# A change to a kernel

A Trainium2 kernel in raw Bass. Each change is traced through the code before it is run; then its result is given, and at the end why.

## The inputs

The reference program's inputs, by name, type and shape:

~~~text
x: float32 [16, 256, 256]
ctx_1024: float32 [16, 256, 256]
L0_attn_w_qkv: float32 [256, 768]
L0_attn_w_o: float32 [256, 256]
L0_xattn_Wq: float32 [256, 256]
L0_xattn_bq: float32 [256]
L0_xattn_Wk: float32 [256, 256]
L0_xattn_bk: float32 [256]
L0_xattn_Wv: float32 [256, 256]
L0_xattn_bv: float32 [256]
L0_xattn_Wo: float32 [256, 256]
L0_xattn_bo: float32 [256]
L0_ffn_w_gate: int32 [768, 256]
L0_ffn_w_up: int32 [768, 256]
L0_ffn_w_down: int32 [256, 768]
~~~

## The kernel

This version passes the check below. Parts that the changes do not touch are left out, as marked.

~~~python
from contextlib import ExitStack
import concourse.bass as bass
from concourse import mybir
P = 128
SEQS, SEQ, D = 16, 256, 256
HEADS, HD = 16, 16
HIDDEN = 768
TT = SEQ // P
DK = D // P
HK = HIDDEN // P
PAIRS = HEADS // 2
SLOT = P // 2
TERMS = 3 * HD
VW = 32
VSTEP = 20
VCOLS = HEADS * VSTEP + VW - VSTEP
EPS = 1e-5
MASKED = -1e30
# ... lines 19 to 21 left out
WEIGHTS = ["sq", "sk", "sv", "so", "cq", "ck", "cv", "co"]
BUFFERS = ("s0", "s1", "c0", "c1")
BLOCKS = {"q": ("hi", "hi", "lo"), "k": ("lo", "hi", "hi")}
BANKS = 3
# ... lines 26 to 31 stand in the diff
WEIGH_AT = {"s": (3, 4, 7, 9), "c": (3, 4, 7, 8)}
PLACES = {
    ("split", "x"): ("s", -12.55), ("project", "sq"): ("s", -10.2), ("project", "sk"): ("s", -5.1), ("value", "sv"): ("s", -2.3),
    ("maxima", "s"): ("s", 7.8), ("normalise", "s", 0): ("s", 20.5), ("normalise", "s", 1): ("s", 20.51), ("turn", "s"): ("s", 21.5),
# ... lines 36 to 42 left out
ELSEWHERE = {
    ("split", "x"): {0: -4.6, 1: -7.55, 2: -8.5, 12: -13.6, 15: -6.6}, ("project", "sq"): {0: -2.3, 1: -5.3, 2: -6.3, 15: -4.5},
    ("project", "sk"): {0: -1.3, 1: -3.3, 2: -4.3, 15: -3.3}, ("value", "sv"): {0: -0.3, 1: -3.3, 15: -2.2},
    ("transpose", "x1"): {0: 24.65, 1: 24.65, 15: 24.65}, ("project", "cq"): {0: 25.7, 1: 25.7, 14: 28.9, 15: 25.7},
    ("transpose", "x2"): {13: 26.65, 14: 26.65, 15: 24.65}, ("gate", "", 0): {13: 28.7, 14: 27.7, 15: 24.7},
    ("up", "", 0): {12: 30.8, 13: 28.75, 14: 27.75, 15: 24.72}, ("gate", "", 1): {12: 30.85, 13: 29.7, 14: 28.7, 15: 24.75},
    ("up", "", 1): {0: 31.55, 13: 29.75, 14: 28.75, 15: 25.75}, ("gate", "", 2): {12: 32.6, 13: 30.7, 14: 29.7, 15: 25.8},
# ... lines 50 to 55 stand in the diff
        at.append((t, len(at), step))
# ... lines 57 to 62 stand in the diff
                put(t0 + pair + 0.1, "scores", kind, n, pair)
                put(t0 + LAG + pair + 0.2, "exps", kind, n, pair)
                if kind == "s":
                    put(t0 + pair + 0.3, "mask", kind, n, pair)
            for w in range(4):
                put(t0 + LAG + WEIGH_AT[kind][w], "weigh", kind, n, w)
    for place, (kind, offset) in PLACES.items():
# ... lines 70 to 80 stand in the diff
STAGE = {(kind, n): stage_of(kind, n) for kind in "sc" for n in range(SEQS)}
BUFFER = {(kind, n): kind + str(n % 2) for kind, n in STAGE}
BUFFER["s", 2], BUFFER["c", SEQS - 2], BUFFER["c", SEQS - 1] = "c1", "s0", "s1"
IN_ORDER = sorted(STAGE, key=STAGE.get)
USED_BEFORE = {}
for at, stage in enumerate(IN_ORDER):
    USED_BEFORE[stage] = next((other for other in reversed(IN_ORDER[:at]) if BUFFER[other] == BUFFER[stage]), None)
def signals(step):
    kind, what, n, i = step
    out = {}
    if kind in BANKED:
        out["made"] = 1
        out[drained_by(step)] = 1
    if kind in ("transpose", "project", "turn", "gate"):
# ... lines 95 to 110 stand in the diff
            out["masked"] = 1
    if kind == "weigh":
        out["summed"] = out["unweighed"] = 1
    if kind == "split":
        out["split"] = 1
        out["loaded_" + what] = 16
    if kind == "norm":
        out["stats"] = out["normed"] = 1
        if what == "y":
            out[f"stored{n % ROWS}"] = 16
        if what == "s":
            out[f"loaded_rows{n % ROWS}"] = 16
    if (kind, what) == ("transpose", "x1"):
        out["residual"] = 1
# ... lines 125 to 153 stand in the diff
    stack = ExitStack()
    with stack:
        def sb(name, shape, dt=f32):
            return stack.enter_context(nc.sbuf_tensor(name, shape, dt))
# ... lines 158 to 161 left out
        ident = sb("ident", [P, P])
# ... lines 163 to 165 left out
        b_vo = sb("b_vo", [P, 2, D])
        half = sb("half", [P, 2])
        stacks = {w + b: sb(f"stack_{w}{b}", [P, PAIRS, SEQ], f32r) for b in BUFFERS for w in "qk"}
        values = {b: sb("values_" + b, [P, TT, VCOLS]) for b in BUFFERS}
        landed = {w: sb("landed_" + w, [P, DK, SEQ]) for w in ("x", "ctx")}
        t_hi = {w: sb("t_hi_" + w, [P, DK, SEQ], f32r) for w in ("x", "ctx", "x1", "x2")}
        t_lo = {w: sb("t_lo_" + w, [P, DK, SEQ], f32r) for w in ("x", "ctx", "x1", "x2")}
        rows = [sb(f"rows{b}", [P, TT, D]) for b in range(ROWS)]
        p_hi = [sb(f"p_hi{b}", [P, 2, SEQ], f32r) for b in range(2)]
        p_lo = [sb(f"p_lo{b}", [P, 2, SEQ], f32r) for b in range(2)]
        probs = sb("probs", [P, PROBS, 2, 2 * SEQ])
        o_un = sb("o_un", [P, 4, SEQ])
        o_tok = sb("o_tok", [P, TT, D])
# ... lines 179 to 185 stand in the diff
        h_lo = sb("h_lo", [P, HK, SEQ], f32r)
        tanh = sb("tanh", [P, 2, SEQ])
        hidden = [sb(f"hidden{b}", [P, 2, SEQ]) for b in range(2)]
        bn = sb("bn", [P, 2, 6])
# ... lines 190 to 205 stand in the diff
        def flat(t):
            return t[:].rearrange("p a b c -> p (a b c)") if len(t.shape) == 4 else t[:].rearrange("p a b -> p (a b)")
        w_hi2, w_lo2 = flat(w_hi), flat(w_lo)
        WCOLS = DK * D
        flat_probs = flat(probs)
# ... lines 211 to 223 stand in the diff
        def token_rows(dram, n):
            return dram.rearrange("(n t p) d -> n p t d", t=TT, p=P)[n]
        def bank_of(step):
# ... lines 227 to 270 stand in the diff
                        row = s * SLOT + TERMS
                        sp.dma_start(stacks["q" + BUFFER[what, n]][row:row + 1, :, :].bitcast(f32),
                                     max_t[s * PAIRS:(s + 1) * PAIRS, :].bitcast(f32)).then_inc(sem[f"max_sent{STAGE[what, n] % 2}"], 16)
                if (kind, what) == ("weigh", "s") and i == 0:
# ... lines 275 to 281 stand in the diff
                    sp.dma_start(token_rows(out, n), rows[n % ROWS][:]).then_inc(sem[f"stored{n % ROWS}"], 16)
            for b in range(ROWS):
                sp.wait_ge(sem[f"stored{b}"], TOTAL[f"stored{b}"])
        @block.tensor
        def _(pe):
            def split_matmuls(dst, lhs, rhs):
                terms = [(l, r, k) for k in range(DK) for l, r in ((lhs[0], rhs[0]), (lhs[1], rhs[0]), (lhs[0], rhs[1]))]
# ... lines 289 to 296 stand in the diff
                    if held:
                        pe.wait_ge(sem[drained_by(held)], AFTER[held, drained_by(held)])
                if kind == "transpose":
                    pe.wait_ge(sem["normed"], AFTER[("norm", {"x1": "s", "x2": "c"}[what], n, 0), "normed"])
                    for k in range(DK):
                        for tt in range(TT):
                            last = nc.tensor.transpose(two(bank)[:, k, tt * P:(tt + 1) * P],
                                                       rows[n % ROWS][:, tt, k * P:(k + 1) * P], ident[:])
                    last.then_inc(sem["made"], 1)
                if kind in ("project", "value"):
                    src = {"s": "x", "c": "ctx"}[what[0]] if what != "cq" else "x1"
                    if src == "x1":
                        pe.wait_ge(sem["drained"], AFTER[("transpose", "x1", n, 0), "drained"])
# ... lines 310 to 316 stand in the diff
                        if kind == "project":
                            last = split_matmuls(two(bank)[:, m, :],
                                                 [lambda k, w_=w_: w_[:, w, k, cols] for w_ in (w_hi, w_lo)],
                                                 [lambda k, t_=t_: t_[src][:, k, :] for t_ in (t_hi, t_lo)])
                        else:
                            last = split_matmuls(two(bank)[:, m, :],
                                                 [lambda k, t_=t_: t_[src][:, k, cols] for t_ in (t_hi, t_lo)],
                                                 [lambda k, w_=w_: w_[:, w, k, :] for w_ in (w_hi, w_lo)])
                    last.then_inc(sem["made"], 1)
                if kind in ("scores", "exps"):
                    q, k = (stacks[w + BUFFER[what, n]] for w in "qk")
                if kind == "scores":
                    if i == 0:
# ... lines 330 to 354 stand in the diff
                if kind == "exps":
# ... lines 356 to 368 stand in the diff
                    v = values[BUFFER[what, n]]
                    if i == 0:
                        made = ("value", what + "v", n, 0)
                        pe.wait_ge(sem[drained_by(made)], AFTER[made, drained_by(made)])
                    ready = "masked" if what == "s" else "exps"
                    pe.wait_ge(sem[ready], AFTER[("exps", what, n, 2 * i + 1), ready])
                    if AHEAD[step, "unweighed"]:
                        pe.wait_ge(sem["unweighed"], AHEAD[step, "unweighed"])
                    for kt in range(TT):
                        first = P if (kt == 1 and what == "s") else 0
                        for c in range(4):
                            head = 4 * i + c
                            weighed = probs[:, PAIR_AT["exps", what, n, 2 * i + c // 2], c % 2, kt * SEQ:(kt + 1) * SEQ - first]
                            last = nc.tensor.matmul(summed[c * VW:(c + 1) * VW, i % 2, first:SEQ],
                                                    v[:, kt, head * VSTEP:head * VSTEP + VW], weighed,
# ... lines 384 to 397 stand in the diff
                    for g in range(4):
                        last = nc.tensor.transpose(bank[:, g * P:(g + 1) * P], o_un[:, g, i * P:(i + 1) * P], ident[:])
                    last.then_inc(sem["made"], 1)
                if kind == "turn":
                    pe.wait_ge(sem["drained"], AFTER[("normalise", what, n, 1), "drained"])
                    for k in range(DK):
                        for tt in range(TT):
                            last = nc.tensor.transpose(two(bank)[:, k, tt * P:(tt + 1) * P], o_tok[:, tt, k * P:(k + 1) * P], ident[:])
                    last.then_inc(sem["made"], 1)
# ... lines 407 to 413 stand in the diff
                        last = split_matmuls(two(bank)[:, m, :],
                                             [lambda k, t_=t_: t_[:, k, tok] for t_ in (o_hi, o_lo)],
                                             [lambda k, w_=w_: w_[:, w, k, :] for w_ in (w_hi, w_lo)])
                    last.then_inc(sem["made"], 1)
# ... lines 418 to 424 stand in the diff
                            for part in (t_hi["x2"], t_lo["x2"]):
                                last = nc.tensor.matmul(two(bank)[:, c, :], gate_up[:, int(kind == "up"), k, h * P:(h + 1) * P], part[:, k, :],
                                                        start=(k == 0 and part is t_hi["x2"]), stop=(k == DK - 1 and part is t_lo["x2"]))
                    last.then_inc(sem["made"], 1)
                if kind == "down":
                    pe.wait_ge(sem["hidden"], AFTER[("up", "", n, KK - 1), "hidden"])
                    for m in range(TT):
                        tok = slice(m * P, (m + 1) * P)
                        for k in range(HK):
                            for part in (h_hi, h_lo):
                                last = nc.tensor.matmul(two(bank)[:, m, :], part[:, k, tok], down_w[:, k, :],
                                                        start=(k == 0 and part is h_hi), stop=(k == HK - 1 and part is h_lo))
# ... lines 437 to 448 stand in the diff
                    act.wait_ge(sem["made"], AFTER[step, "made"])
                    dst = o_hi if kind == "turn" else t_hi[what]
                    nc.scalar.activation(flat(dst), bank, ACT.Identity).then_inc(sem["high"], 1)
                if kind == "project":
                    place = PLACE[step]
                    act.wait_ge(sem["made"], AFTER[step, "made"])
# ... lines 455 to 458 left out
                    dst = p_hi[place % 2]
                    if what[0] == "s":
                        nc.scalar.activation(flat(dst), bank, ACT.Identity).then_inc(sem["high"], 1)
                    else:
                        first = 0 if what == "cq" else 2
# ... lines 464 to 486 stand in the diff
                    if GATE_AT[step]:
                        before = GATES[GATE_AT[step] - 1]
                        act.wait_ge(sem["drained"], AFTER[before, "drained"])
                    nc.scalar.activation(flat(tanh), bank, ACT.Tanh, scale=0.5 * QSCALE).then_inc(sem["high"], 1)
        @block.vector
        def _(dve):
            own = [0]
            def settle(ins):
# ... lines 495 to 511 stand in the diff
                    bank = bank_of(step)
                if kind in ("transpose", "turn"):
                    dve.wait_ge(sem["high"], AFTER[step, "high"])
                    hi, lo = (o_hi, o_lo) if kind == "turn" else (t_hi[what], t_lo[what])
                    nc.vector.tensor_tensor(flat(lo), bank, flat(hi).bitcast(f32), ALU.subtract).then_inc(sem["drained"], 1)
                if kind == "project":
                    dve.wait_ge(sem["high"], AFTER[step, "high"])
                    hi, lo = p_hi[PLACE[step] % 2], p_lo[PLACE[step] % 2]
                    if what[0] == "s":
                        nc.vector.tensor_tensor(flat(lo), bank, flat(hi).bitcast(f32), ALU.subtract).then_inc(sem["drained"], 1)
                    else:
                        first = 0 if what == "cq" else 2
                        for m in range(2):
                            last = nc.vector.scalar_tensor_tensor(out=lo[:, m, :], in0=two(bank)[:, m, :], scalar=b_qk[:, first + m:first + m + 1],
                                                                  in1=hi[:, m, :].bitcast(f32), op0=ALU.add, op1=ALU.subtract)
                        last.then_inc(sem["drained"], 1)
# ... lines 528 to 534 stand in the diff
                                            b_vo[:, 0, :].rearrange("p (h d) -> p h d", h=HEADS).unsqueeze(1).broadcast_to([P, TT, HEADS, HD]),
                                            ALU.add).then_inc(sem["drained"], 1)
                if (kind, what) == ("scores", "c") or kind == "mask":
# ... lines 538 to 556 stand in the diff
                    settle(nc.vector.reciprocal(inv[:, i, :], heads[:, :, HD]))
                    nc.vector.tensor_tensor(o_tok[:, i, :].rearrange("p (h d) -> p h d", d=HD), heads[:, :, 0:HD],
                                            inv[:, i, :].unsqueeze(2).broadcast_to([P, HEADS, HD]), ALU.mult).then_inc(sem["drained"], 1)
                if kind == "output":
                    mine = rows[n % ROWS]
                    dve.wait_ge(sem["made"], AFTER[step, "made"])
# ... lines 563 to 565 left out
                    else:
                        dve.wait_ge(sem["residual"], AFTER[("transpose", "x1", n, 0), "residual"])
                    nc.vector.tensor_tensor(flat(mine), bank, flat(mine), ALU.add).then_inc(sem["drained"], 1)
                if kind == "gate":
                    at = GATE_AT[step]
                    dve.wait_ge(sem["high"], AFTER[step, "high"])
                    if at >= 2:
                        freed = ("up",) + GATES[at - 2][1:]
                        dve.wait_ge(sem["hidden"], AFTER[freed, "hidden"])
                    nc.vector.scalar_tensor_tensor(out=flat(hidden[at % 2]), in0=flat(tanh), scalar=1.0, in1=bank,
                                                   op0=ALU.add, op1=ALU.mult).then_inc(sem["drained"], 1)
                if kind == "up":
                    gate = ("gate",) + step[1:]
                    mine = flat(hidden[GATE_AT[gate] % 2])
                    dve.wait_ge(sem["made"], AFTER[step, "made"])
                    dve.wait_ge(sem["drained"], AFTER[gate, "drained"])
                    nc.vector.tensor_tensor(mine, bank, mine, ALU.mult).then_inc(sem["drained"], 1)
                if kind == "down":
                    mine = flat(rows[n % ROWS])
                    dve.wait_ge(sem["made"], AFTER[step, "made"])
                    nc.vector.scalar_tensor_tensor(out=mine, in0=bank, scalar=0.5 * QSCALE ** 3, in1=mine,
                                                   op0=ALU.mult, op1=ALU.add).then_inc(sem["drained"], 1)
                if kind == "norm":
                    added = ("down", "", n, 0) if what == "y" else ("output", what, n, 0)
                    dve.wait_ge(sem["drained"], AFTER[added, "drained"])
                    nc.vector.bn_stats(bn[:, 0, :], rows[n % ROWS][:, 0, :])
                    settle(nc.vector.bn_stats(bn[:, 1, :], rows[n % ROWS][:, 1, :]))
                    nc.vector.bn_aggr(moments[what][:, 0, :], bn[:, 0, :])
# ... lines 594 to 625 stand in the diff
                    if n:
                        for reader in READERS[what]:
                            done = reader + (n - 1, 0)
                            pool.wait_ge(sem["made"], AFTER[done, "made"])
# ... lines 630 to 638 stand in the diff
                    nc.gpsimd.affine_select(out=blocks, in_=blocks, compare_op=ALU.is_ge, fill=0.0, base=0,
                                            pattern=[[0, 2], [0, 2], [1, P]], channel_multiplier=-1).then_inc(sem["masked"], 1)
                if kind == "up":
                    gate = ("gate",) + step[1:]
                    mine = flat(hidden[GATE_AT[gate] % 2])
                    hi, lo = (t[:, 2 * i:2 * i + 2, :].rearrange("p a b -> p (a b)") for t in (h_hi, h_lo))
                    pool.wait_ge(sem["drained"], AFTER[step, "drained"])
                    if n:
                        down = ("down", "", n - 1, 0)
                        pool.wait_ge(sem["made"], AFTER[down, "made"])
                    settle(nc.gpsimd.tensor_copy(hi, mine))
                    nc.gpsimd.tensor_tensor(lo, mine, hi.bitcast(f32), ALU.subtract).then_inc(sem["hidden"], 1)
                if kind == "norm":
                    mine, mo = rows[n % ROWS], moments[what]
                    pool.wait_ge(sem["stats"], AFTER[step, "stats"])
# ... lines 654 to 659 left out
                    last.then_inc(sem["normed"], 1)
# ... lines 661 to 664 left out
                    pool.wait_ge(sem["made"], AFTER[step, "made"])
                    nc.gpsimd.tensor_tensor(mine[:], mine[:], b_vo[:, 1, :].unsqueeze(1).broadcast_to([P, TT, D]),
                                            ALU.add).then_inc(sem["residual"], 1)
def _constants():
    import numpy as np
    row = np.arange(P)
    mask = np.where(row[None, :] > row[:, None], MASKED, 0.0).astype(np.float32)
    return np.eye(P, dtype=np.float32), mask
# ... lines 673 to 687 left out
    weights = np.stack([rows(m) for m in mats], 1).reshape(P, -1)
    gate_up = np.stack([rows(a["L0_ffn_w_gate"].T), rows(a["L0_ffn_w_up"].T)], 1).reshape(P, -1)
    down = rows(a["L0_ffn_w_down"].T).reshape(P, -1)
    eye, mask = _constants()
    bias_qk = np.concatenate([by_dimension(a["L0_xattn_b" + n]).reshape(2, P).T for n in "qk"], 1)
    bias_vo = np.broadcast_to(np.stack([a["L0_xattn_bv"], a["L0_xattn_bo"]])[None], (P, 2, D))
# ... lines 694 to 706 left out
~~~

## The check

Each version is built for the chip and then run in the instruction-level simulator with its race detector on. The run must end, and the outputs must be finite and agree with the reference within bounds. A version can fail by a data race, a semaphore race, a deadlock, NaN or inf, wrong values, a read of memory that it has not written, or a refusal by the build. The simulator fills memory that was never written with NaN and refuses most reads of bytes that still belong to an earlier tile.

## Change 1, to the kernel above

~~~diff
--- before.py
+++ after.py
@@ -26,6 +26,8 @@
 PROBS = 3
 ROWS = 5
 KK = HK // 2
+LOTS = 8
+CASTS_AT = 6.4
 LAG = 11
 SELF_AT = {0: 0, 1: 8, 2: 16, **{n: 22 + 16 * (n - 2) for n in range(3, SEQS - 1)}, SEQS - 1: 222}
 CROSS_AT = {**{n: 30 + 16 * n for n in range(SEQS - 4)}, 12: 230, 13: 238, 14: 246, 15: 254}
@@ -50,6 +52,7 @@
     ("up", "", 2): {3: 33.9, 13: 31.75, 14: 29.75, 15: 25.85}, ("down", ""): {1: 35.9, 13: 32.9, 14: 30.9, 15: 26.9},
     ("norm", "y"): {13: 32.95, 14: 30.95, 15: 26.95}, ("split", "ctx"): {12: -10.55, 14: -10.4, 15: -10.6}, ("normalise", "s", 0): {14: 20.4},
 }
+LATER = {"act": {}, "dve": {"transpose": 0.62, "project": 0.62, "turn": 0.62, "gate": 0.62, "up": 0.62}, "pool": {}, "sp": {}}
 def schedule():
     at = []
     def put(t, *step):
@@ -57,6 +60,8 @@
     starts = {"s": SELF_AT, "c": CROSS_AT}
     for order, name in enumerate(WEIGHTS):
         put(-9 + order / 10 if order < 3 else -0.2 + order / 100, "prepare", name, 0, 0)
+    for lot in range(LOTS):
+        put(CASTS_AT + lot / 10, "cast", "", lot, 0)
     for kind in "sc":
         for n, t0 in starts[kind].items():
             for pair in range(PAIRS):
@@ -70,11 +75,17 @@
         for n, t0 in starts[kind].items():
             part = place[2] if len(place) == 3 else 0
             put(t0 + ELSEWHERE.get(place, {}).get(n, offset), place[0], place[1], n, part)
-    return [step for _, _, step in sorted(at)]
-STEPS = schedule()
+    orders = {"pe": [step for _, _, step in sorted(at)]}
+    for engine, later in LATER.items():
+        orders[engine] = [step for _, _, step in sorted((t + later.get(step[0], 0), m, step) for t, m, step in at)]
+    return orders
+ORDERS = schedule()
+STEPS = ORDERS["pe"]
 BANKED = ("maxima", "normalise", "turn", "output", "project", "value", "transpose", "gate", "up", "down")
 def drained_by(step):
     return "drained_act" if step[:2] == ("value", "sv") else "drained"
+def prepared_by(weight):
+    return "prepared" if weight in FIRST_WEIGHTS else "prepared_later"
 def stage_of(kind, n):
     begins = sorted([(t, "s", m) for m, t in SELF_AT.items()] + [(t, "c", m) for m, t in CROSS_AT.items()])
     return [b[1:] for b in begins].index((kind, n))
@@ -95,16 +106,10 @@
         out["high"] = 1
     if kind == "project":
         out["stacked_" + what[1] + BUFFER[what[0], n]] = 96
-    if kind == "scores":
-        out["row_max"] = 1
-        if what == "c":
-            out["scores"] = 1
-    if kind == "mask":
-        out["scores"] = 1
+    if kind == "mask" or (kind, what) == ("scores", "c"):
+        out["scores"] = out["row_max"] = 1
     if kind == "maxima":
         out[f"max_sent{STAGE[what, n] % 2}"] = 32
-        if what == "s":
-            out["gathered"] = 1
     if kind == "exps":
         out["logits"] = out["exps"] = 1
         if what == "s":
@@ -125,29 +130,53 @@
     if kind == "up":
         out["hidden"] = 1
     if kind == "prepare":
-        out["prepared"] = 1
+        out["weight_high"] = 1
+        out["prepared" if what in FIRST_WEIGHTS else "prepared_later"] = 1
+    if kind == "cast":
+        out["ffn_made"] = 1
     return out
+FIRST_WEIGHTS = WEIGHTS[:3]
 NAMES = sorted({name for step in STEPS for name in signals(step)})
+RAISED_BY = {"made": "pe", "scores": "pe", "logits": "pe", "summed": "pe", "high": "act", "exps": "act", "unweighed": "act", "drained_act": "act",
+             "weight_high": "act", "drained": "dve", "row_max": "dve", "stats": "dve", "prepared": "dve", "prepared_later": "pool",
+             "masked": "pool", "split": "pool", "normed": "pool", "residual": "pool", "hidden": "pool", "ffn_made": "pool"}
 def marks():
-    after, ahead, total = {}, {}, {name: 0 for name in NAMES}
-    for step in STEPS:
-        for name in NAMES:
+    after, ahead, total = {}, {}, {}
+    for name in NAMES:
+        total[name] = 0
+        for step in ORDERS[RAISED_BY.get(name, "sp")]:
             ahead[step, name] = total[name]
-        for name, by in signals(step).items():
-            total[name] += by
-            after[step, name] = total[name]
+            by = signals(step).get(name, 0)
+            if by:
+                total[name] += by
+                after[step, name] = total[name]
     return after, ahead, total
 AFTER, AHEAD, TOTAL = marks()
 BANK_OF = {step: i % BANKS for i, step in enumerate(s for s in STEPS if s[0] in BANKED)}
 HELD = [s for s in STEPS if s[0] in BANKED]
 HOLDER = {step: HELD[i - BANKS] if i >= BANKS else None for i, step in enumerate(HELD)}
-ONES = {"ks0": 2, "ks1": 4, "kc1": 6, "kc0": 8, "values": 12}
+ONES = 2 * 16 * len(BUFFERS)
 PROJECTS = [s for s in STEPS if s[0] == "project"]
 PLACE = {step: i for i, step in enumerate(PROJECTS)}
 GATES = [s for s in STEPS if s[0] == "gate"]
 GATE_AT = {step: i for i, step in enumerate(GATES)}
 READERS = {"x": (("project", "sq"), ("project", "sk"), ("value", "sv")), "ctx": (("project", "ck"), ("value", "cv"))}
-PAIR_AT = {step: i % PROBS for i, step in enumerate(s for s in STEPS if s[0] == "exps")}
+EXPS = [s for s in STEPS if s[0] == "exps"]
+PAIR_AT = {step: i % PROBS for i, step in enumerate(EXPS)}
+SCORES = [s for s in STEPS if s[0] == "scores"]
+EARLY = sum(STEPS.index(s) < STEPS.index(EXPS[0]) for s in SCORES)
+LATE = sum(STEPS.index(s) < STEPS.index(SCORES[-1]) for s in EXPS)
+SIDE = {step: i % 2 if i < EARLY else 0 for i, step in enumerate(SCORES)}
+SIDE.update({step: (i - LATE) % 2 if i >= LATE else 1 for i, step in enumerate(EXPS)})
+SIDE_USED = {}
+for at, step in enumerate(SCORES):
+    SIDE_USED[step] = next((other for other in reversed(SCORES[:at]) if SIDE[other] == SIDE[step]), None)
+for at, step in enumerate(EXPS):
+    SIDE_USED[step] = next((other for other in reversed(EXPS[:at]) if SIDE[other] == SIDE[step]), None)
+    if SIDE_USED[step] is None:
+        SIDE_USED[step] = next((other for other in reversed(SCORES) if SIDE[other] == SIDE[step]), None)
+def reduced(scores):
+    return ("mask",) + scores[1:] if scores[1] == "s" else scores
 def decoder_layer(nc, x, xt, ctxt, weights, w_gate_up, w_down, bias_qk, bias_vo, ident_in, mask_in, out):
     f32, f32r, bf16, i32 = mybir.dt.float32, mybir.dt.float32r, mybir.dt.bfloat16, mybir.dt.int32
     ALU, ACT, AX = mybir.AluOpType, mybir.ActivationFunctionType, mybir.AxisListType.X
@@ -179,7 +208,6 @@
         o_hi = sb("o_hi", [P, DK, SEQ], f32r)
         o_lo = sb("o_lo", [P, DK, SEQ], f32r)
         row_max = sb("row_max", [P, 2, 3, HEADS])
-        late_max = sb("late_max", [P, 2, HEADS])
         max_t = sb("max_t", [HEADS, SEQ], f32r)
         inv = sb("inv", [P, 2, HEADS])
         h_hi = sb("h_hi", [P, HK, SEQ], f32r)
@@ -190,16 +218,15 @@
         moments = {w: sb("moments_" + w, [P, TT, 2]) for w in ("s", "c", "y")}
         minus, ve, rstd, shift = (sb(name, [P, TT]) for name in ("minus", "ve", "rstd", "shift"))
         general = stack.enter_context(nc.psum_tensor("general", [P, BANKS, 512], f32))
-        score = stack.enter_context(nc.psum_tensor("score", [P, 2, 512], f32))
-        logit = stack.enter_context(nc.psum_tensor("logit", [P, 2, 512], f32))
+        sides = [stack.enter_context(nc.psum_tensor(name, [P, 2, 512], f32)) for name in ("score", "logit")]
         summed = stack.enter_context(nc.psum_tensor("summed", [P, 2, SEQ], f32))
         sem = {name: stack.enter_context(nc.semaphore(name)) for name in NAMES}
-        lots = WEIGHTS + ["small", "bias_vo", "mask"] + [f"ffn{n}" for n in range(8)]
+        lots = WEIGHTS + ["small", "bias_vo", "mask"] + [f"ffn{n}" for n in range(LOTS)]
         arrived = {name: stack.enter_context(nc.semaphore("arrived_" + name)) for name in lots}
-        weight_high = stack.enter_context(nc.semaphore("weight_high"))
         consts_made = stack.enter_context(nc.semaphore("consts_made"))
+        ones_set = stack.enter_context(nc.semaphore("ones_set"))
         ones_made = stack.enter_context(nc.semaphore("ones_made"))
-        ffn_made = stack.enter_context(nc.semaphore("ffn_made"))
+        values_made = stack.enter_context(nc.semaphore("values_made"))
         dve_own = stack.enter_context(nc.semaphore("dve_own"))
         pool_own = stack.enter_context(nc.semaphore("pool_own"))
         block = stack.enter_context(nc.Block())
@@ -211,13 +238,13 @@
         weight_lot = {w: flat_probs[:, i * WCOLS:(i + 1) * WCOLS] for i, w in enumerate(WEIGHTS[:6])}
         weight_lot["cv"], weight_lot["co"] = flat(hidden[0]), flat(hidden[1])
         gu, dn = flat(gate_up), flat(down_w)
-        FFN_LOTS = [(flat(rows[1]), w_gate_up[:, 0:512], gu[:, 0:512]),
+        FFN_LOTS = [(flat(rows[0]), w_down[:, 512:1024], dn[:, 512:1024]),
+                    (flat(o_un), w_gate_up[:, 2048:3072], gu[:, 2048:3072]),
+                    (flat(o_tok), w_down[:, 0:512], dn[:, 0:512]),
+                    (flat(rows[1]), w_gate_up[:, 0:512], gu[:, 0:512]),
                     (flat(rows[2]), w_gate_up[:, 512:1024], gu[:, 512:1024]),
                     (flat(rows[3]), w_gate_up[:, 1024:1536], gu[:, 1024:1536]),
                     (flat(rows[4]), w_gate_up[:, 1536:2048], gu[:, 1536:2048]),
-                    (flat(o_un), w_gate_up[:, 2048:3072], gu[:, 2048:3072]),
-                    (flat(o_tok), w_down[:, 0:512], dn[:, 0:512]),
-                    (flat(rows[0]), w_down[:, 512:1024], dn[:, 512:1024]),
                     (flat(tanh), w_down[:, 1024:1536], dn[:, 1024:1536])]
         def feature_rows(dram, n):
             return dram.rearrange("(n p) c -> n p c", p=P)[n]
@@ -227,44 +254,52 @@
             return general[:, BANK_OF[step], :]
         def two(bank):
             return bank.rearrange("p (a b) -> p a b", a=2)
+        def landing(eng, what, n):
+            eng.dma_start(flat(landed[what]), feature_rows({"x": xt, "ctx": ctxt}[what], n)).then_inc(sem["loaded_" + what], 16)
         @block.sync
         def _(sp):
-            def landing(what, n):
-                sp.dma_start(flat(landed[what]), feature_rows({"x": xt, "ctx": ctxt}[what], n)).then_inc(sem["loaded_" + what], 16)
-            sp.dma_start(weight_lot["sq"], weights[:, 0:WCOLS]).then_inc(arrived["sq"], 16)
-            landing("x", 0)
-            for i, w in enumerate(WEIGHTS[1:3]):
-                sp.dma_start(weight_lot[w], weights[:, (i + 1) * WCOLS:(i + 2) * WCOLS]).then_inc(arrived[w], 16)
+            def weight(w):
+                at = WEIGHTS.index(w) * WCOLS
+                sp.dma_start(weight_lot[w], weights[:, at:at + WCOLS]).then_inc(arrived[w], 16)
+            weight("sq")
+            weight("sk")
             sp.dma_start(ident[:], ident_in).then_inc(arrived["small"], 16)
             sp.dma_start(b_qk[:], bias_qk).then_inc(arrived["small"], 16)
             sp.dma_start(tanh[:, 0, 0:P], mask_in).then_inc(arrived["mask"], 16)
-            for i, w in enumerate(WEIGHTS[3:]):
-                sp.dma_start(weight_lot[w], weights[:, (i + 3) * WCOLS:(i + 4) * WCOLS]).then_inc(arrived[w], 16)
-            sp.dma_start(b_vo[:], bias_vo).then_inc(arrived["bias_vo"], 16)
-            landing("ctx", 0)
-            for n, (lot, src, _) in enumerate(FFN_LOTS):
-                if n == len(FFN_LOTS) - 1:
-                    sp.wait_ge(consts_made, 1)
-                sp.dma_start(lot.bitcast(i32), src).then_inc(arrived[f"ffn{n}"], 16)
-            for step in STEPS:
+            for w in WEIGHTS[3:]:
+                weight(w)
+            for step in ORDERS["sp"]:
                 kind, what, n, i = step
                 if kind == "split" and n + 1 < SEQS:
                     sp.wait_ge(sem["split"], AFTER[step, "split"])
-                    landing(what, n + 1)
+                    landing(sp, what, n + 1)
                 if kind == "project":
-                    sp.wait_ge(sem["drained"], AFTER[step, "drained"])
                     place, b = PLACE[step] % 2, what[1] + BUFFER[what[0], n]
                     user = USED_BEFORE[what[0], n]
                     if user:
                         sp.wait_ge(sem["logits"], AFTER[("exps",) + user + (PAIRS - 1,), "logits"])
-                    elif what[1] == "k":
-                        sp.wait_ge(ones_made, ONES[b])
-                    for s in range(2):
-                        for blk, part in enumerate(BLOCKS[what[1]]):
-                            row = s * SLOT + blk * HD
-                            src = {"hi": p_hi, "lo": p_lo}[part][place]
-                            sp.dma_start(stacks[b][row:row + HD, :, :].bitcast(f32),
-                                         src[:, s, :].bitcast(f32)).then_inc(sem["stacked_" + b], 16)
+                    for part, tile, ready in (("hi", p_hi, "high"), ("lo", p_lo, "drained")):
+                        sp.wait_ge(sem[ready], AFTER[step, ready])
+                        for s in range(2):
+                            for blk in range(3):
+                                if BLOCKS[what[1]][blk] != part or (n, s, part) == (0, 1, "hi"):
+                                    continue
+                                row = s * SLOT + blk * HD
+                                sp.dma_start(stacks[b][row:row + HD, :, :].bitcast(f32),
+                                             tile[place][:, s, :].bitcast(f32)).then_inc(sem["stacked_" + b], 16)
+                if step == ("project", "sk", 0, 0):
+                    sp.wait_ge(ones_set, 1)
+                    for b in BUFFERS:
+                        for s in range(2):
+                            row = s * SLOT + TERMS
+                            sp.dma_start(stacks["k" + b][row:row + 1, :, :].bitcast(f32),
+                                         max_t[0:PAIRS, :].bitcast(f32)).then_inc(ones_made, 16)
+                    landing(sp, "ctx", 0)
+                    for m, (lot, src, _) in enumerate(FFN_LOTS):
+                        if m == len(FFN_LOTS) - 1:
+                            sp.wait_ge(consts_made, 1)
+                        sp.dma_start(lot.bitcast(i32), src).then_inc(arrived[f"ffn{m}"], 16)
+                    sp.dma_start(b_vo[:], bias_vo).then_inc(arrived["bias_vo"], 16)
                 if kind == "maxima":
                     sp.wait_ge(sem["drained"], AFTER[step, "drained"])
                     for s in range(2):
@@ -275,7 +310,7 @@
                     if n >= ROWS:
                         sp.wait_ge(sem[f"stored{n % ROWS}"], AFTER[("norm", "y", n - ROWS, 0), f"stored{n % ROWS}"])
                     else:
-                        sp.wait_ge(ffn_made, 1)
+                        sp.wait_ge(sem["ffn_made"], TOTAL["ffn_made"])
                     sp.dma_start(rows[n % ROWS][:], token_rows(x, n)).then_inc(sem[f"loaded_rows{n % ROWS}"], 16)
                 if (kind, what) == ("norm", "y"):
                     sp.wait_ge(sem["normed"], AFTER[step, "normed"])
@@ -289,8 +324,15 @@
                 for m, (l, r, k) in enumerate(terms):
                     last = nc.tensor.matmul(dst, l(k), r(k), start=(m == 0), stop=(m == len(terms) - 1))
                 return last
-            for step in STEPS:
+            for step in ORDERS["pe"]:
                 kind, what, n, i = step
+                if kind in ("scores", "mask", "exps"):
+                    side = sides[SIDE[("scores" if kind == "mask" else kind,) + step[1:]]]
+                    used = SIDE_USED.get(step)
+                    if used and used[0] == "scores":
+                        pe.wait_ge(sem["row_max"], AFTER[reduced(used), "row_max"])
+                    if used and used[0] == "exps":
+                        pe.wait_ge(sem["exps"], AFTER[used, "exps"])
                 if kind in BANKED:
                     bank = bank_of(step)
                     held = HOLDER[step]
@@ -310,7 +352,8 @@
                     else:
                         pe.wait_ge(sem["split"], AFTER[("split", src, n, 0), "split"])
                     if n == 0:
-                        pe.wait_ge(sem["prepared"], AFTER[("prepare", what, 0, 0), "prepared"])
+                        made = prepared_by(what)
+                        pe.wait_ge(sem[made], AFTER[("prepare", what, 0, 0), made])
                     w = WEIGHTS.index(what)
                     for m in range(2):
                         cols = slice(m * P, (m + 1) * P)
@@ -330,25 +373,23 @@
                         for w in "qk":
                             name = "stacked_" + w + BUFFER[what, n]
                             pe.wait_ge(sem[name], AFTER[("project", what + w, n, 0), name])
-                    if AHEAD[step, "row_max"]:
-                        pe.wait_ge(sem["row_max"], AHEAD[step, "row_max"])
                     for qt in range(TT):
                         for s in range(2):
                             part = slice(s * SLOT, s * SLOT + TERMS)
                             queries = q[part, i, qt * P:(qt + 1) * P]
                             if what == "c":
-                                last = nc.tensor.matmul(two(score[:, s, :])[:, qt, :], queries, k[part, i, :], start=True, stop=True)
+                                last = nc.tensor.matmul(two(side[:, s, :])[:, qt, :], queries, k[part, i, :], start=True, stop=True)
                             elif qt == 0:
-                                nc.tensor.matmul(score[:, s, 0:P], queries, k[part, i, 0:P], start=True, stop=False, skip_group_check=True)
+                                nc.tensor.matmul(side[:, s, 0:P], queries, k[part, i, 0:P], start=True, stop=False, skip_group_check=True)
                             else:
-                                nc.tensor.matmul(score[:, s, P:3 * P], queries, k[part, i, :], start=False, stop=False, skip_group_check=True)
+                                nc.tensor.matmul(side[:, s, P:3 * P], queries, k[part, i, :], start=False, stop=False, skip_group_check=True)
                     if what == "c":
                         last.then_inc(sem["scores"], 1)
                 if kind == "mask":
                     if (n, i) == (0, 0):
                         pe.wait_ge(consts_made, 1)
                     for s in range(2):
-                        diagonal = score[:, s, :].rearrange("p (a b c) -> p a b c", a=2, b=2)[:, :, 0, :]
+                        diagonal = side[:, s, :].rearrange("p (a b c) -> p a b c", a=2, b=2)[:, :, 0, :]
                         last = nc.tensor.matmul(diagonal, ident_bf[:], causal[:].unsqueeze(1).broadcast_to([P, 2, P]),
                                                 start=False, stop=True, skip_group_check=True)
                     last.then_inc(sem["scores"], 1)
@@ -356,13 +397,12 @@
                     if i == 0:
                         name = f"max_sent{STAGE[what, n] % 2}"
                         pe.wait_ge(sem[name], AFTER[("maxima", what, n, 0), name])
-                    if AHEAD[step, "exps"]:
-                        pe.wait_ge(sem["exps"], AHEAD[step, "exps"])
+                        pe.wait_ge(ones_made, ONES)
                     for kt in range(TT):
                         for s in range(2):
                             part = slice(s * SLOT, s * SLOT + TERMS + 1)
                             first = P if (kt == 1 and what == "s") else 0
-                            last = nc.tensor.matmul(logit[:, s, kt * SEQ:(kt + 1) * SEQ - first], k[part, i, kt * P:(kt + 1) * P],
+                            last = nc.tensor.matmul(side[:, s, kt * SEQ:(kt + 1) * SEQ - first], k[part, i, kt * P:(kt + 1) * P],
                                                     q[part, i, first:SEQ], start=True, stop=True)
                     last.then_inc(sem["logits"], 1)
                 if kind == "weigh":
@@ -384,14 +424,10 @@
                                                     start=(kt == 0), stop=(kt == 1), skip_group_check=True)
                     last.then_inc(sem["summed"], 1)
                 if kind == "maxima":
-                    if what == "s":
-                        pe.wait_ge(sem["gathered"], AFTER[step, "gathered"])
-                    else:
-                        pe.wait_ge(sem["row_max"], AFTER[("scores", what, n, PAIRS - 1), "row_max"])
+                    pe.wait_ge(sem["row_max"], AFTER[reduced(("scores", what, n, PAIRS - 1)), "row_max"])
                     par = STAGE[what, n] % 2
-                    for qt in range(TT):
-                        src = late_max[:, par, :] if (what == "s" and qt == 1) else row_max[:, par, qt, :]
-                        last = nc.tensor.transpose(bank[0:HEADS, qt * P:(qt + 1) * P], src, ident[:])
+                    for place, part in enumerate((0, 1) if what == "c" else (0, 1, 0, 2)):
+                        last = nc.tensor.transpose(bank[0:HEADS, place * P:(place + 1) * P], row_max[:, par, part, :], ident[:])
                     last.then_inc(sem["made"], 1)
                 if kind == "normalise":
                     pe.wait_ge(sem["unweighed"], AFTER[("weigh", what, n, 3), "unweighed"])
@@ -407,7 +443,8 @@
                 if kind == "output":
                     pe.wait_ge(sem["drained"], AFTER[("turn", what, n, 0), "drained"])
                     if n == 0:
-                        pe.wait_ge(sem["prepared"], AFTER[("prepare", what + "o", 0, 0), "prepared"])
+                        made = prepared_by(what + "o")
+                        pe.wait_ge(sem[made], AFTER[("prepare", what + "o", 0, 0), made])
                     w = WEIGHTS.index(what + "o")
                     for m in range(TT):
                         tok = slice(m * P, (m + 1) * P)
@@ -418,7 +455,7 @@
                 if kind in ("gate", "up"):
                     pe.wait_ge(sem["drained"], AFTER[("transpose", "x2", n, 0), "drained"])
                     if n == 0:
-                        pe.wait_ge(ffn_made, 1)
+                        pe.wait_ge(sem["ffn_made"], TOTAL["ffn_made"])
                     for c in range(2):
                         h = 2 * i + c
                         for k in range(DK):
@@ -437,12 +474,15 @@
                     last.then_inc(sem["made"], 1)
         @block.scalar
         def _(act):
-            for step in STEPS:
+            landing(nc.scalar, "x", 0)
+            at = WEIGHTS.index("sv") * WCOLS
+            nc.scalar.dma_start(weight_lot["sv"], weights[:, at:at + WCOLS]).then_inc(arrived["sv"], 16)
+            for step in ORDERS["act"]:
                 kind, what, n, i = step
                 if kind == "prepare":
                     w = WEIGHTS.index(what)
                     act.wait_ge(arrived[what], 16)
-                    nc.scalar.copy(w_hi2[:, w * WCOLS:(w + 1) * WCOLS], weight_lot[what]).then_inc(weight_high, 1)
+                    nc.scalar.copy(w_hi2[:, w * WCOLS:(w + 1) * WCOLS], weight_lot[what]).then_inc(sem["weight_high"], 1)
                 if kind in BANKED:
                     bank = bank_of(step)
                 if kind in ("transpose", "turn"):
@@ -464,23 +504,32 @@
                         nc.scalar.activation(dst[:, 0, :], two(bank)[:, 0, :], ACT.Identity, bias=b_qk[:, first:first + 1])
                         nc.scalar.activation(dst[:, 1, :], two(bank)[:, 1, :], ACT.Identity,
                                              bias=b_qk[:, first + 1:first + 2]).then_inc(sem["high"], 1)
+                    if n == 0:
+                        act.wait_ge(sem["high"], AFTER[step, "high"])
+                        b = what[1] + BUFFER[what[0], n]
+                        for blk in range(3):
+                            if BLOCKS[what[1]][blk] == "hi":
+                                row = SLOT + blk * HD
+                                nc.scalar.dma_start(stacks[b][row:row + HD, :, :].bitcast(f32),
+                                                    dst[:, 1, :].bitcast(f32)).then_inc(sem["stacked_" + b], 16)
                 if (kind, what) == ("value", "sv"):
                     act.wait_ge(sem["made"], AFTER[step, "made"])
                     if n == 0:
-                        act.wait_ge(ones_made, ONES["values"])
+                        act.wait_ge(values_made, 1)
                     nc.scalar.copy(values[BUFFER["s", n]][:, :, 0:HEADS * VSTEP].rearrange("p t (h c) -> p t h c", c=VSTEP)[:, :, :, 0:HD],
                                    bank.rearrange("p (t h d) -> p t h d", t=TT, h=HEADS)).then_inc(sem["drained_act"], 1)
                 if kind == "weigh":
                     act.wait_ge(sem["summed"], AFTER[step, "summed"])
                     if (what, n, i) == ("s", 0, 0):
-                        act.wait_ge(ffn_made, 1)
+                        act.wait_ge(sem["ffn_made"], TOTAL["ffn_made"])
                     nc.scalar.copy(o_un[:, i, :], summed[:, i % 2, :]).then_inc(sem["unweighed"], 1)
                 if kind == "exps":
                     width = 2 * SEQ if what == "c" else SEQ + P
                     act.wait_ge(sem["logits"], AFTER[step, "logits"])
                     if (what, n, i) == ("s", 0, 0):
-                        act.wait_ge(sem["prepared"], TOTAL["prepared"])
-                    nc.scalar.activation(probs[:, PAIR_AT[step], :, 0:width], logit[:, :, 0:width], ACT.Exp,
+                        for made in ("prepared", "prepared_later"):
+                            act.wait_ge(sem[made], TOTAL[made])
+                    nc.scalar.activation(probs[:, PAIR_AT[step], :, 0:width], sides[SIDE[step]][:, :, 0:width], ACT.Exp,
                                          scale=CROSS_SCALE if what == "c" else SELF_SCALE).then_inc(sem["exps"], 1)
                 if kind == "gate":
                     act.wait_ge(sem["made"], AFTER[step, "made"])
@@ -495,17 +544,17 @@
                 own[0] += 1
                 ins.then_inc(dve_own, 1)
                 dve.wait_ge(dve_own, own[0])
-            for step in STEPS:
+            for step in ORDERS["dve"]:
                 kind, what, n, i = step
-                if step == ("scores", "s", 0, 0):
+                if step == ("project", "sq", 0, 0):
                     dve.wait_ge(arrived["small"], 32)
                     nc.vector.tensor_copy(ident_bf[:], ident[:])
                     dve.wait_ge(arrived["mask"], 16)
                     nc.vector.tensor_copy(causal[:], tanh[:, 0, 0:P]).then_inc(consts_made, 1)
-                if kind == "prepare":
+                if kind == "prepare" and what in FIRST_WEIGHTS:
                     w = WEIGHTS.index(what)
                     part = slice(w * WCOLS, (w + 1) * WCOLS)
-                    dve.wait_ge(weight_high, AFTER[step, "prepared"])
+                    dve.wait_ge(sem["weight_high"], AFTER[step, "weight_high"])
                     nc.vector.tensor_tensor(w_lo2[:, part], weight_lot[what], w_hi2[:, part].bitcast(f32),
                                             ALU.subtract).then_inc(sem["prepared"], 1)
                 if kind in BANKED:
@@ -528,7 +577,7 @@
                 if (kind, what) == ("value", "cv"):
                     dve.wait_ge(sem["made"], AFTER[step, "made"])
                     if n == 0:
-                        dve.wait_ge(ones_made, ONES["values"])
+                        dve.wait_ge(values_made, 1)
                         dve.wait_ge(arrived["bias_vo"], 16)
                     nc.vector.tensor_tensor(values[BUFFER["c", n]][:, :, 0:HEADS * VSTEP].rearrange("p t (h c) -> p t h c", c=VSTEP)[:, :, :, 0:HD],
                                             bank.rearrange("p (t h d) -> p t h d", t=TT, h=HEADS),
@@ -538,19 +587,20 @@
                     parts = 2 if what == "c" else 3
                     dve.wait_ge(sem["scores"], AFTER[step, "scores"])
                     dst = row_max[:, STAGE[what, n] % 2, 0:parts, :].rearrange("p q (s t) -> p s q t", s=2)[:, :, :, i]
-                    src = score[:, :, 0:512 if what == "c" else 3 * P].rearrange("p s (q k) -> p s q k", q=parts)
+                    src = sides[SIDE[("scores",) + step[1:]]][:, :, 0:512 if what == "c" else 3 * P].rearrange("p s (q k) -> p s q k", q=parts)
                     nc.vector.tensor_reduce(dst, src, AX, ALU.max, negate=True).then_inc(sem["row_max"], 1)
                 if kind == "maxima":
                     par = STAGE[what, n] % 2
-                    if what == "s":
-                        dve.wait_ge(sem["row_max"], AFTER[("scores", what, n, PAIRS - 1), "row_max"])
-                        nc.vector.tensor_tensor(late_max[:, par, :], row_max[:, par, 1, :], row_max[:, par, 2, :],
-                                                ALU.min).then_inc(sem["gathered"], 1)
                     dve.wait_ge(sem["made"], AFTER[step, "made"])
                     sent = f"max_sent{1 - par}"
                     if AHEAD[step, sent]:
                         dve.wait_ge(sem[sent], AHEAD[step, sent])
-                    nc.vector.tensor_copy(max_t[:], bank[0:HEADS, 0:SEQ]).then_inc(sem["drained"], 1)
+                    else:
+                        dve.wait_ge(ones_made, ONES)
+                    if what == "c":
+                        nc.vector.tensor_copy(max_t[:], bank[0:HEADS, 0:SEQ]).then_inc(sem["drained"], 1)
+                    else:
+                        nc.vector.tensor_reduce(max_t[:], bank[0:HEADS, :].rearrange("p (a q) -> p q a", a=2), AX, ALU.min).then_inc(sem["drained"], 1)
                 if kind == "normalise":
                     heads = bank.rearrange("p (h c) -> p h c", c=VW)
                     dve.wait_ge(sem["made"], AFTER[step, "made"])
@@ -594,32 +644,19 @@
                     nc.vector.bn_aggr(moments[what][:, 1, :], bn[:, 1, :]).then_inc(sem["stats"], 1)
         @block.gpsimd
         def _(pool):
-            own, ones_done = [0], [0]
+            own = [0]
             def settle(ins):
                 own[0] += 1
                 ins.then_inc(pool_own, 1)
                 pool.wait_ge(pool_own, own[0])
-            def ones(b):
-                for row in (SLOT // 2, SLOT + SLOT // 2):
-                    if ones_done[0]:
-                        pool.wait_ge(ones_made, ones_done[0])
-                    nc.gpsimd.memset(stacks[b][row:row + SLOT // 2, :, :].bitcast(f32), 1.0).then_inc(ones_made, 1)
-                    ones_done[0] += 1
-                pool.wait_ge(ones_made, ones_done[0])
-            def constants():
-                for b in ("ks1", "kc1", "kc0"):
-                    ones(b)
-                for b in BUFFERS:
-                    settle(nc.gpsimd.memset(values[b][:], 0.0))
-                    nc.gpsimd.memset(values[b][:, :, 0:HEADS * VSTEP].rearrange("p t (h c) -> p t h c", c=VSTEP)[:, :, :, HD:HD + 1],
-                                     1.0).then_inc(ones_made, 1)
-                for m, (lot, _, dst) in enumerate(FFN_LOTS):
-                    pool.wait_ge(arrived[f"ffn{m}"], 16)
-                    last = nc.gpsimd.tensor_copy(dst, lot.bitcast(i32))
-                last.then_inc(ffn_made, 1)
             settle(nc.gpsimd.memset(half[:], -0.5))
-            ones("ks0")
-            for step in STEPS:
+            nc.gpsimd.memset(max_t[:].bitcast(f32), 1.0).then_inc(ones_set, 1)
+            pool.wait_ge(ones_set, 1)
+            for b in BUFFERS:
+                settle(nc.gpsimd.memset(values[b][:], 0.0))
+                last = nc.gpsimd.memset(values[b][:, :, 0:HEADS * VSTEP].rearrange("p t (h c) -> p t h c", c=VSTEP)[:, :, :, HD:HD + 1], 1.0)
+            last.then_inc(values_made, 1)
+            for step in ORDERS["pool"]:
                 kind, what, n, i = step
                 if kind == "split":
                     pool.wait_ge(sem["loaded_" + what], AFTER[step, "loaded_" + what])
@@ -630,9 +667,16 @@
                     settle(nc.gpsimd.tensor_copy(flat(t_hi[what]), flat(landed[what])))
                     nc.gpsimd.tensor_tensor(flat(t_lo[what]), flat(landed[what]), flat(t_hi[what]).bitcast(f32),
                                             ALU.subtract).then_inc(sem["split"], 1)
-                    if (what, n) == ("x", 0):
-                        pool.wait_ge(sem["split"], AFTER[step, "split"])
-                        constants()
+                if kind == "prepare" and what not in FIRST_WEIGHTS:
+                    w = WEIGHTS.index(what)
+                    part = slice(w * WCOLS, (w + 1) * WCOLS)
+                    pool.wait_ge(sem["weight_high"], AFTER[step, "weight_high"])
+                    nc.gpsimd.tensor_tensor(w_lo2[:, part], weight_lot[what], w_hi2[:, part].bitcast(f32),
+                                            ALU.subtract).then_inc(sem["prepared_later"], 1)
+                if kind == "cast":
+                    lot, _, dst = FFN_LOTS[n]
+                    pool.wait_ge(arrived[f"ffn{n}"], 16)
+                    nc.gpsimd.tensor_copy(dst, lot.bitcast(i32)).then_inc(sem["ffn_made"], 1)
                 if kind == "exps" and what == "s":
                     pool.wait_ge(sem["exps"], AFTER[step, "exps"])
                     blocks = probs[:, PAIR_AT[step], :, :].rearrange("p s (a b) -> p s a b", a=2)[:, :, :, 0:P]
~~~

### Trace

1. The diff, in order.
- Constants: `LOTS = 8`, `CASTS_AT = 6.4`. `LATER` delays some DVE steps by 0.62. `schedule()` puts eight "cast" steps and returns one order per engine.
- Signals: "row_max" moves to the mask step for self attention, "gathered" goes, and weight_high, prepared_later and ffn_made become counted names. `marks()` counts each name in its raiser's order. `ONES` becomes 2*16*4 = 128.
- `SIDE` and `SIDE_USED`: the two PSUM pairs score and logit become `sides`, shared by scores and exps.
- `late_max` goes. FFN lots are reordered. Semaphores ones_set and values_made are added.
- SP: loads reordered, hi parts sent before lo, ones rows sent by DMA from `max_t`, and ctx/FFN/b_vo loads moved after project sk 0.
- PE: side waits replace the AHEAD waits; maxima transposes four blocks for "s".
- ACT: issues x 0, sv and some stack DMAs. DVE: prepares three weights only, and maxima uses a min reduce. Pool: values memsets first, later weights, casts.

2. Ones rows. Does every reader of row 48 or 112 in the k stacks have a writer? `nc.gpsimd.memset(max_t[:].bitcast(f32), 1.0).then_inc(ones_set, 1)`, then SP waits `ones_set` and sends 4 buffers x 2 rows, 16 each: 128. PE reads `TERMS + 1` = 49 rows only after `pe.wait_ge(ones_made, ONES)`. The later DVE write to `max_t` in the first maxima has AHEAD of max_sent1 = 0, so it takes `dve.wait_ge(ones_made, ONES)`. Closed; the unfilled rows 49 to 63 are outside the slice.

3. Stack DMAs at n = 0. Does the count of 96 hold? For q, BLOCKS is hi, hi, lo. SP sends hi for s = 0 (2) and lo for both s (2); ACT sends hi for s = 1 (2), after `act.wait_ge(sem["high"], AFTER[step, "high"])`. That is 6 x 16 = 96, and k gives the same. Stages s 0 and c 0 are the first users of s0 and c0, so ACT needs no logits wait.

4. Values. Only the last ones memset raises `values_made`. Each Q7 core starts instruction N+1 after finishing its share of N, by the Trainium skill's GPSIMD page, and completion needs all eight cores. The last completion therefore covers the earlier memsets, and `settle` orders each zero fill before its ones column. Closed.

5. FFN lots. Widths: down 512 + 512 + 512 = 1536, gate/up 4 x 512 + 1024 = 3072, which is 2 x 2 x 768. The last lot lands in `tanh` after `consts_made`, which DVE raises at project sq 0. Each cast waits its own arrival and raises `ffn_made`, total 8; SP row loads, ACT weigh and PE gate wait 8. Pool casts at 6.4 to 7.1 come before its exps at 11.2. Closed.

6. Maxima for "s". Bank columns hold parts 0, 1, 0, 2. With `a=2` the pairs are (0,0) and (1,2), and the min of negated maxima gives the right row values. Four 128-column blocks fill exactly 512 columns of one bank. DVE reads one PSUM tensor and writes SBUF. The output is a 4-byte f32r tile; the Trainium skill does not say that a min may not write it.

7. Sides, first trips. The puts are `t0 + pair + 0.1` for scores, `t0 + LAG + pair + 0.2` for exps, `t0 + pair + 0.3` for mask, with LAG 11, SELF_AT[0] = 0 and SELF_AT[1] = 8.
- Scores s 0: 0.1 to 7.1, numbers 0 to 7. Scores s 1: 8.1, 9.1, 10.1, 11.1, numbers 8 to 11.
- First exps: 0 + 11 + 0 + 0.2 = 11.2.
So `EARLY` = 12, and numbers 0 to 11 alternate: number 11, ("scores","s",1,3), has side 1. Number 12 onward has side 0.
Score 2 waits the mask of score 0 at 0.3 and comes itself at 2.1, so that trip is in order. Score 11 waits the reduced score 9 (mask at 9.3): also in order. Score 12 at 12.1 waits score 10's mask at 10.3: in order.

8. The hand-over of side 1 to exps. Which step does the first exps wait on? EXPS[0] has side 1, since 0 < LATE. There is no earlier exps, so `SIDE_USED[step] = next((other for other in reversed(SCORES) if SIDE[other] == SIDE[step]), None)` picks the last score of side 1, which is number 11. On PE:
`if used and used[0] == "scores": pe.wait_ge(sem["row_max"], AFTER[reduced(used), "row_max"])`.
`reduced` turns it into ("mask","s",1,3). Only DVE raises row_max, once per mask so far, so the value waited for is 12.

9. Can row_max reach 12 then? DVE's twelfth reduction first does `dve.wait_ge(sem["scores"], AFTER[step, "scores"])`, with value 12. For self attention PE raises "scores" only in the mask branch: `last.then_inc(sem["scores"], 1)`. That mask's time is 8 + 3 + 0.3 = 11.3, while exps 0 is at 11.2. PE has no delay in LATER and walks `ORDERS["pe"]` in time order: score 11 (11.1), exps 0 (11.2), mask (11.3). At 11.2 it has raised scores 11 times, so row_max stops at 11 and PE waits for 12. The increment that would release it stands behind the wait in PE's own queue. PE waits on DVE, DVE on PE: a closed cycle.

10. Does any other step raise row_max or scores in time? Cross scores do both, but CROSS_AT starts at 30. The mask branch is the only source before that. No left-out place entry moves scores, exps or masks: their puts are printed in the loop itself. The cycle stands on every schedule.

11. Remaining places. The late hand-over: the last score is c 15 pair 7 at 261.1, a cross score reduced with its own step, so the first late exps on side 0 (261.2) waits an issue already made. That one closes. The 0.62 DVE delay: n = 15 has transpose x2 at 278.65 and gate at 278.70, shifted together, so their order holds; other places depend on PLACES lines left out.

12. Weighing. The loads, casts, counts and reductions before 11.2 close. The certain fault is the self-mask case: the score owning side 1 is not yet masked when the first exps wants its banks, and PE waits for a reduction whose trigger it has not issued. The forecast is a deadlock at ("exps","s",0,0), before any output is stored.

Verdict before the run: it deadlocks (chance of passing: 3 in 100).

### Result

The version deadlocked.

~~~text
DeadlockException: Deadlock detected!
simulate(): machine quiescent with 23 timeline(s) still parked — deadlock:
  core 0 I-10607: parked on SemWait { wait: SyncWait { sync_type: semaphore, id: 123, ant_name: Some("scores"), wait_mode: sem_ge_imm, wait_value: Some(12), wait_reg: None }, receive_overhead_ns: 7 }
  core 0 I-1060: parked on SemWait { wait: SyncWait { sync_type: semaphore, id: 122, ant_name: Some("row_max"), wait_mode: sem_ge_imm, wait_value: Some(12), wait_reg: None }, receive_overhead_ns: 12 }
  core 0 I-12522: parked on SemWait { wait: SyncWait { sync_type: semaphore, id: 102, ant_name: Some("exps"), wait_mode: sem_ge_imm, wait_value: Some(1), wait_reg: None }, receive_overhead_ns: 35 }
[cut]
~~~

## Trying a fix

Steps 8 and 9 found it: `row_max` 12 is PE's park, `scores` 12 is DVE's, and `exps` 1 follows; the rest is cut. The `EARLY` line set it off. A repair must count a score only if its reduced step precedes the first exps.

~~~diff
--- before.py
+++ after.py
@@ -165,5 +165,7 @@
 PAIR_AT = {step: i % PROBS for i, step in enumerate(EXPS)}
 SCORES = [s for s in STEPS if s[0] == "scores"]
-EARLY = sum(STEPS.index(s) < STEPS.index(EXPS[0]) for s in SCORES)
+def reduced(scores):
+    return ("mask",) + scores[1:] if scores[1] == "s" else scores
+EARLY = sum(STEPS.index(reduced(s)) < STEPS.index(EXPS[0]) for s in SCORES)
 LATE = sum(STEPS.index(s) < STEPS.index(SCORES[-1]) for s in EXPS)
 SIDE = {step: i % 2 if i < EARLY else 0 for i, step in enumerate(SCORES)}
@@ -176,6 +178,4 @@
     if SIDE_USED[step] is None:
         SIDE_USED[step] = next((other for other in reversed(SCORES) if SIDE[other] == SIDE[step]), None)
-def reduced(scores):
-    return ("mask",) + scores[1:] if scores[1] == "s" else scores
 def decoder_layer(nc, x, xt, ctxt, weights, w_gate_up, w_down, bias_qk, bias_vo, ident_in, mask_in, out):
     f32, f32r, bf16, i32 = mybir.dt.float32, mybir.dt.float32r, mybir.dt.bfloat16, mybir.dt.int32
~~~

`EARLY` becomes 11, so scores 10 and 11 both take side 0. Score 11 waits for the mask at 10.3, and the first exps waits for score 9's mask at 9.3; PE has issued both by then. No tile or count changes. The remaining risk is a second fault that the early deadlock hid, chiefly in the delayed DVE order, whose left-out places cannot be traced. Chance of passing: 86 in 100.

The patched version passed the check.

The run confirms that with `EARLY` at 11 the cycle is gone and no second fault shows; the patched version was not run on a chip. The patch cures the fault. "No tile or count changes" is too wide: the first exps now waits for row_max 10. Score 11 moves to the other pair, waits for score 10's reduction and gives up the overlap with it. "A repair must count" is too narrow as well: an exps offset above the mask's 0.3 would put mask 11 ahead of the first exps and open the same cycle. That was not run, and left-out places could bear on it.

## Why change 1 failed

The rule comes from the code: a wait cannot precede, on the same queue, the instruction it depends on. Before the change exps had their own `logit` tensor and waited for no score's reduction to free its banks; `max_sent` tied them to the reductions of their own stage. A chip would hang too (not run): the Trainium skill lists unsatisfiable semaphore waits as a hang cause, and TensorE pulls only LDWEIGHTS ahead.

The trace in hindsight. The forecast was right. Steps 7 to 9 decided it, and they hold. Step 11 puts transpose x2 and gate of n = 15 at "278.65" and "278.70"; both add 254, the cross start, while the kind that fixes their base is in left-out PLACES lines, so those times are an assumption. Step 6 left open whether a min may write the f32r `max_t`. The build accepted it, and the pass of the patched version, in which `max_t` feeds every stage's exps, shows that its values serve. It does not show that each is the exact maximum, since a shift common to a query's keys divides out in the normalising.

To carry over. When a change gives a step a new wait, as here where a buffer pair is handed from one group of steps to another, check that the increments it counts do not need, directly or through another engine, an instruction, here the mask, that the same queue issues later.
